# A change to a kernel

A Trainium2 kernel in raw Bass. Each change is traced through the code before it is run; then its result is given, and at the end why.

## The inputs

From the reference program:

~~~python
kernel_name = 'mk_xattn_ffn_d1_seqx_r4_735e3a'
~~~

The reference program's inputs, by name, type and shape:

~~~text
x: float32 [64, 128, 256]
ctx_1024: float32 [64, 128, 256]
mask_Bx1x1xS2_if1: int32 [64, 1, 1, 128]
L0_xattn_Wv: float32 [256, 256]
L0_xattn_bv: float32 [256]
L0_xattn_Wk: float32 [256, 256]
L0_xattn_bk: float32 [256]
L0_xattn_Wq: float32 [256, 256]
L0_xattn_bq: float32 [256]
L0_xattn_Wo: float32 [256, 256]
L0_xattn_bo: float32 [256]
L0_ffn_W1: float32 [256, 1024]
L0_ffn_b1: float32 [1024]
L0_ffn_W2: float32 [1024, 256]
L0_ffn_b2: float32 [256]
~~~

## The kernel

This version passes the check below. Parts that the changes do not touch are left out, as marked.

~~~python
import numpy as np
import concourse.bass as bass
from concourse import mybir
from contextlib import ExitStack
B, S, E, HEADS, F = 64, 128, 256, 16, 1024
D = E // HEADS
P = 128
GB = 2
T = GB * S
GROUPS = B // GB
KT = E // P
FT = F // P
HH = P // D
QUADS = HEADS // 4
EPS = 1e-5
MASKED = float(np.float32(-1e20))
SCORE_SCALE = 1.0 / float(np.sqrt(D))
PAIRS = ((0, 0), (0, 1), (1, 0), (0, 2), (1, 1), (2, 0))
ROWS_PRODUCTS = len(PAIRS) * D
# ... lines 20 to 26 stand in the diff
        self.pair, self.k, self.in_loop = pair, k, in_loop
    def has(self, stage):
        return self.in_loop or 0 <= self.k - LAG[stage] < GROUPS
    def before(self):
        return Step(self.pair, self.k - 1, self.in_loop)
    def parity(self, stage):
        return (self.k - LAG[stage]) % 2
    def group(self, stage):
        return self.pair * 2 + (self.k - LAG[stage])
    def count(self, stage, per, done):
        return self.pair * (2 * per) + (per * (self.k - LAG[stage]) + done)
    def count_alternate(self, stage, per, done):
        return self.pair * per + (per * ((self.k - LAG[stage]) // 2) + done)
def split3(value):
    parts, rest = [], np.float32(value)
    for _ in range(3):
        bits = np.array(rest, np.float32).view(np.uint32).astype(np.uint64)
        bits = ((bits + 0x7FFF + ((bits >> 16) & 1)) & 0xFFFF0000).astype(np.uint32)
        part = bits.view(np.float32)
        parts.append(float(part))
        rest = np.float32(rest - part)
    return parts
def build(nc, x, ctx_t, mask, wq, wk, wv, wo, w1, w2, bq, bk, bv, bo, b1, b2, out):
# ... lines 50 to 52 left out
    out_g = out.rearrange("(g j) p e -> g p j e", j=GB)
    mask_g = mask.rearrange("(g j) a b k -> g (a b) (j k)", j=GB)
    ctx = ExitStack()
    with ctx:
        def sb(name, shape, dt=fp32):
            return ctx.enter_context(nc.sbuf_tensor(name, shape, dt))
        def sem(name):
            return ctx.enter_context(nc.semaphore(name))
# ... lines 61 to 64 left out
        bq_col, bk_col, b1_col = sb("bq_col", [P, KT]), sb("bk_col", [P, KT]), sb("b1_col", [P, FT])
        bv_row, bo_row, b2_row = sb("bv_row", [P, 1, E]), sb("bo_row", [P, 1, E]), sb("b2_row", [P, 1, E])
        ident = sb("ident", [P, P])
        ident_bf = sb("ident_bf", [P, P], bf16)
        minus_half = sb("minus_half", [P, GB])
        x_in = [sb(f"x_in{i}", [P, GB, E]) for i in range(2)]
        n_stats, n_mv = sb("n_stats", [P, GB, 6]), sb("n_mv", [P, GB, 2])
        n_var, n_rstd = sb("n_var", [P, GB]), sb("n_rstd", [P, GB])
        xn = sb("xn", [P, GB, E])
# ... lines 74 to 87 stand in the diff
        probs = sb("probs", [P, HEADS, S])
# ... lines 89 to 95 stand in the diff
        x2T_hi, x2T_lo = sb("x2T_hi", [P, KT, T], f32r), sb("x2T_lo", [P, KT, T], f32r)
        hid = [sb(f"hid{i}", [P, 2, T]) for i in range(2)]
        hid_hi, hid_lo = sb("hid_hi", [P, FT, T], f32r), sb("hid_lo", [P, FT, T], f32r)
        scores = [ctx.enter_context(nc.psum_tensor(f"scores{i}", [P, HEADS // 2, S], fp32)) for i in range(2)]
        attn_ps = ctx.enter_context(nc.psum_tensor("attn_ps", [P, QUADS, S], fp32))
# ... lines 101 to 110 stand in the diff
        ctx_hi_done, ctx_lo_done = sem("ctx_hi_done"), sem("ctx_lo_done")
        q_mm, k_mm, v_mm = sem("q_mm"), sem("k_mm"), sem("v_mm")
        q_out, k_out, q_hi_done, k_hi_done = sem("q_out"), sem("k_out"), sem("q_hi_done"), sem("k_hi_done")
        q_split, k_split, v_done = sem("q_split"), sem("k_split"), sem("v_done")
        q_rows_in, k_rows_in = [sem("q_rows_in0"), sem("q_rows_in1")], [sem("k_rows_in0"), sem("k_rows_in1")]
        scores_mm, max_done, max_split, maxT_mm, max_rows_done = sem("scores_mm"), sem("max_done"), sem("max_split"), sem("maxT_mm"), sem("max_rows_done")
        max_rows_in, shifted_mm, probs_done, attn_mm, attn_out = sem("max_rows_in"), sem("shifted_mm"), sem("probs_done"), sem("attn_mm"), sem("attn_out")
        packed = sem("packed")
        recip_done, attn_norm, attn_split, o_mm = sem("recip_done"), sem("attn_norm"), sem("attn_split"), sem("o_mm")
        res_bias, x2_done, x2_bias_done = sem("res_bias"), sem("x2_done"), sem("x2_bias_done")
        c_bn, c_ag, c_var_done, c_pow = sem("c_bn"), sem("c_ag"), sem("c_var_done"), sem("c_pow")
        x2n_done, x2T_mm, x2T_hi_done, x2T_lo_done = sem("x2n_done"), sem("x2T_mm"), sem("x2T_hi_done"), sem("x2T_lo_done")
        hid_mm, hid_out, hid_hi_done, hid_lo_done = sem("hid_mm"), sem("hid_out"), sem("hid_hi_done"), sem("hid_lo_done")
        f_mm, y_done = sem("f_mm"), sem("y_done")
        act_passed, sp_passed, pool_passed, dve_passed, pe_passed = sem("act_passed"), sem("sp_passed"), sem("pool_passed"), sem("dve_passed"), sem("pe_passed")
        def alone(eng, passed, semaphore, value):
            if isinstance(value, int):
                if value > 0:
                    eng.wait_ge(semaphore, value)
# ... lines 130 to 139 stand in the diff
            here = [(st, f) for f in FILLS[:names.index(name)] if f[2] == me[2] and st.has(f[1])]
            prev, back = st, []
            while not here and not back:
                prev = prev.before()
                if not prev.in_loop and prev.k < 0:
                    return
                back = [(prev, f) for f in FILLS if f[2] == me[2] and prev.has(f[1])]
            at, f = (here or back)[-1]
# ... lines 148 to 160 stand in the diff
        def _(sp):
            def load_group(st):
                group, par = st.group("N"), st.parity("N")
                if st.in_loop or st.k > 1:
# ... lines 165 to 176 left out
            for t, v in ((bq_col, bq), (bk_col, bk), (b1_col, b1)):
                sp.dma_start(t[:, :], v).then_inc(consts_loaded, 16)
            for t, v in ((bv_row, bv), (bo_row, bo), (b2_row, b2)):
                sp.dma_start(t[:, 0, :], v.to_broadcast((P, E))).then_inc(consts_loaded, 16)
            def run_step(st):
# ... lines 182 to 217 stand in the diff
                                     k_parts[:, kp, :, :].rearrange("p a t -> p (a t)")).then_inc(k_rows_in[par], 16)
                if st.has("B"):
# ... lines 220 to 232 stand in the diff
                nc.gpsimd.memset(t[:, :], 0.0).then_inc(ident_zeroed, 1)
            pool.wait_ge(ident_zeroed, 2)
            for t in (ident, ident_bf):
                nc.gpsimd.affine_select(out=t[:, :], in_=t[:, :], compare_op=ALU.not_equal, fill=1.0, base=0,
                                        pattern=[[-1, P]], channel_multiplier=1).then_inc(consts_set, 1)
            pair_of_ones = float(np.array([0x3F803F80], np.uint32).view(np.float32)[0])
# ... lines 239 to 249 stand in the diff
                    if st.k == LAG["C"]:
                        pool.wait_ge(consts_loaded, 6 * 16)
# ... lines 252 to 265 stand in the diff
                    alone(pool, pool_passed, attn_norm, st.count("C", 1, 1))
                    alone(pool, pool_passed, o_mm, st.count("C", 1, 0))
                    nc.gpsimd.tensor_scalar(attn_hi[:, :, :], numer[:, :, :], 1.0, 1.0, ALU.mult,
                                            ALU.mult).then_inc(attn_split, 1)
# ... lines 270 to 364 stand in the diff
                    raw = w_raw[:, c0:c0 + w_cols[n]]
                    dve.wait_ge(w_loaded, 6 * 16)
                    nc.vector.tensor_copy(w_hi[n][:, :], raw).then_inc(w_split_hi, 1)
# ... lines 368 to 370 left out
            def run_step(st):
                def statistics(stage, src, stats, mv, var, bn, ag, var_done):
                    for j in range(GB):
                        nc.vector.bn_stats(stats[:, j, :], src[:, j, :]).then_inc(bn, 1)
                    for j in range(GB):
                        alone(dve, dve_passed, bn, st.count(stage, GB, GB))
                        nc.vector.bn_aggr(mv[:, j, :], stats[:, j, :]).then_inc(ag, 1)
                    dve.wait_ge(ag, st.count(stage, GB, GB))
                    nc.vector.tensor_scalar_add(var[:, :], mv[:, :, 1], EPS).then_inc(var_done, 1)
                def normalise(stage, src, mv, rstd, pow_done, dst, done):
                    alone(dve, dve_passed, pow_done, st.count(stage, 1, 1))
                    for j in range(GB):
                        nc.vector.tensor_scalar(dst[:, j, :], src[:, j, :], mv[:, j, 0:1], rstd[:, j:j + 1],
                                                ALU.subtract, ALU.mult).then_inc(done, 1)
                def maxima(j):
# ... lines 386 to 392 left out
                    dve.wait_ge(max_split, st.count("B", 4 * GB, 4 * j + 1))
                    nc.vector.tensor_tensor(max_rest[:, :], minus_max[:, :], max_parts[:, 0, :], ALU.subtract).then_inc(max_split, 1)
                    dve.wait_ge(max_split, st.count("B", 4 * GB, 4 * j + 2))
# ... lines 396 to 473 stand in the diff
                    split_weights(("wo", "w1", "w2"), 3)
            over_steps(dve, run_step)
        @block.tensor
        def _(pe):
            w = {n: (w_hi[n][:, :].rearrange("p (k m) -> p k m", k=KT if n != "w2" else FT),
                     w_lo[n][:, :].rearrange("p (k m) -> p k m", k=KT if n != "w2" else FT)) for n in w_cols}
            def three_passes(out_ap, lhs, rhs, steps, first=True, last=True):
                runs = [(a, b, k) for k in steps for a, b in ((1, 0), (0, 1), (0, 0))]
                for n, (a, b, k) in enumerate(runs):
                    ins = nc.tensor.matmul(out_ap, lhs(a, k), rhs(b, k), start=first and n == 0,
                                           stop=last and n == len(runs) - 1)
                return ins
            def run_step(st):
                def score_rows(j, rows, done, slot_free):
                    par = st.parity("B")
                    for half in range(2):
                        slot_free(half)
                        for i in range(8):
# ... lines 492 to 494 left out
                            a, b = (qs, ks) if rows == ROWS_MASK else (ks, qs)
                            ins = nc.tensor.matmul(scores[half][:, i, :], a, b, start=True, stop=True)
                        ins.then_inc(done, 1)
                def plain_scores(j):
# ... lines 499 to 505 stand in the diff
                        if st.in_loop or st.k > LAG["B"] or j > 0:
                            pe.wait_ge(probs_done, st.count("B", 2 * GB, 2 * j - 1 + half))
                    score_rows(j, ROWS_MASK, scores_mm, slot_free)
                def max_transpose(j):
                    alone(pe, pe_passed, max_split, st.count("B", 4 * GB, 4 * j + 4))
                    alone(pe, pe_passed, attn_out, st.count("B", GB, j))
                    nc.tensor.transpose(max_ps, max_parts[:, :, :].rearrange("p a h -> p (a h)"),
                                        ident_bf[:, :]).then_inc(maxT_mm, 1)
# ... lines 514 to 518 left out
                def attend(j):
                    par = st.parity("B")
                    pe.wait_ge(probs_done, st.count("B", 2 * GB, 2 * j + 2))
                    pe.wait_ge(v_done, st.count("B", 1, 1))
# ... lines 523 to 620 stand in the diff
    import concourse.bacc as bacc
    from concourse.bass_utils import run_bass_kernel_spmd
    n = {k.replace("L0_xattn_", "").replace("L0_ffn_", ""): np.asarray(v) for k, v in inputs.items()}
    def tiles(w):
# ... lines 625 to 631 stand in the diff
        "mask": n["mask_Bx1x1xS2_if1"],
        "wq": tiles(by_dim(n["Wq"])), "wk": tiles(by_dim(n["Wk"])), "wv": tiles(n["Wv"]), "wo": tiles(wo),
        "w1": tiles(n["W1"]), "w2": tiles(n["W2"]),
# ... lines 635 to 645 left out
~~~

## The check

Each version is built for the chip and then run in the instruction-level simulator with its race detector on. The run must end, and the outputs must be finite and agree with the reference within bounds. A version can fail by a data race, a semaphore race, a deadlock, NaN or inf, wrong values, a read of memory that it has not written, or a refusal by the build. The simulator fills memory that was never written with NaN and refuses most reads of bytes that still belong to an earlier tile. The race detector takes semaphore waits and drains, with what follows from them, as order. Queue order serves between TensorE's matmuls and transposes, except in the row-tile case below; on another engine it does not order a compute instruction's write after an earlier compute instruction's read, whatever the distance. It also counts as data races, when nothing orders them, two engines on one PSUM bank and 32-partition quadrant, reads included; two matmuls from different row tiles of one tiling mode into one bank and quadrant; and two Pool instructions in which different Q7 cores both read or both write the same 16 partitions, the cores being counted from each operand's start partition. A wait on an engine's compute instruction covers its earlier compute instructions. Most reads of SBUF or PSUM bytes last written under another tensor's name are refused, padding included.

## Change 1, to the kernel above

~~~diff
--- before.py
+++ after.py
@@ -20,7 +20,7 @@
 ROWS_MASK = ROWS_PRODUCTS + 3
 ROWS_MAX = ROWS_MASK + 3
 def stage_lags():
-    return {"N": 0, "A": 1, "B": 2, "C": 3, "F": 4}
+    return {"N": 0, "A": 1, "B": 2, "C": 3, "G": 4, "F": 5}
 LAG = stage_lags()
 class Step:
     def __init__(self, pair, k, in_loop):
@@ -74,14 +74,14 @@
         ctx_in = [sb(f"ctx_in{i}", [P, KT, T]) for i in range(2)]
         mask_in = [sb(f"mask_in{i}", [P, T], i32) for i in range(2)]
         keep = sb("keep", [P, T])
-        mask_parts = sb("mask_parts", [1, 3, T], bf16)
+        mask_parts, masked_part = sb("mask_parts", [3, T], bf16), sb("masked_part", [3, 1])
         ctx_hi, ctx_lo = sb("ctx_hi", [P, KT, T], f32r), sb("ctx_lo", [P, KT, T], f32r)
         xnT_hi, xnT_lo = sb("xnT_hi", [P, KT, T], f32r), sb("xnT_lo", [P, KT, T], f32r)
         q_rest, k_rest = sb("q_rest", [P, KT, T]), sb("k_rest", [P, KT, T])
         q_parts, k_parts = sb("q_parts", [P, 3, KT, T], bf16), sb("k_parts", [P, 3, KT, T], bf16)
         q_rows = [sb(f"q_rows{i}", [P, HEADS, T], bf16) for i in range(2)]
         k_rows = [sb(f"k_rows{i}", [P, HEADS, T], bf16) for i in range(2)]
-        v_ones = [sb(f"v_ones{i}", [P, GB, HEADS, 2 * D]) for i in range(2)]
+        v_ones = [sb(f"v_ones{i}", [P, GB, HEADS, D, 2]) for i in range(2)]
         minus_max, max_rest = sb("minus_max", [P, HEADS]), sb("max_rest", [P, HEADS])
         max_parts = sb("max_parts", [P, 3, HEADS], bf16)
         max_rows = sb("max_rows", [3 * HEADS, S], bf16)
@@ -89,7 +89,8 @@
         attn_raw = sb("attn_raw", [P, QUADS, T])
         numer, denom = sb("numer", [P, KT, T]), sb("denom", [P, KT, T])
         attn_hi, attn_lo = sb("attn_hi", [P, KT, T], f32r), sb("attn_lo", [P, KT, T], f32r)
-        x_res, x2, x2_bias = sb("x_res", [P, GB, E]), sb("x2", [P, GB, E]), sb("x2_bias", [P, GB, E])
+        x_res, x2 = sb("x_res", [P, GB, E]), sb("x2", [P, GB, E])
+        x2_bias = [sb(f"x2_bias{i}", [P, GB, E]) for i in range(2)]
         c_stats, c_mv = sb("c_stats", [P, GB, 6]), sb("c_mv", [P, GB, 2])
         c_var, c_rstd = sb("c_var", [P, GB]), sb("c_rstd", [P, GB])
         x2n = sb("x2n", [P, GB, E])
@@ -101,10 +102,10 @@
         bank = {n: ctx.enter_context(nc.psum_tensor(f"bank_{n}", [P, 2, T], fp32)) for n in "ABC"}
         max_ps = attn_ps[:, :, :].rearrange("p a b -> p (a b)").bitcast(bf16)[0:3 * HEADS, 0:S]
         w_loaded, consts_loaded, w_split_hi, w_split = sem("w_loaded"), sem("consts_loaded"), sem("w_split_hi"), sem("w_split")
-        ident_zeroed, consts_set = sem("ident_zeroed"), sem("consts_set")
+        ident_zeroed, consts_set, masked_set = sem("ident_zeroed"), sem("consts_set"), sem("masked_set")
         x_loaded, ctx_loaded = [sem("x_loaded0"), sem("x_loaded1")], [sem("ctx_loaded0"), sem("ctx_loaded1")]
         mask_loaded = [sem("mask_loaded0"), sem("mask_loaded1")]
-        res_loaded, out_stored = sem("res_loaded"), sem("out_stored")
+        res_loaded, out_stored = sem("res_loaded"), [sem("out_stored0"), sem("out_stored1")]
         n_bn, n_ag, n_var_done, n_pow = sem("n_bn"), sem("n_ag"), sem("n_var_done"), sem("n_pow")
         xn_done, xnT_mm, xnT_hi_done, xnT_lo_done = sem("xn_done"), sem("xnT_mm"), sem("xnT_hi_done"), sem("xnT_lo_done")
         keep_done, mask_parts_done = sem("keep_done"), sem("mask_parts_done")
@@ -130,10 +131,11 @@
             else:
                 eng.wait_ge(semaphore, value)
                 eng.sem_inc(passed, 1)
-        FILLS = [("xnT", "A", "C", xnT_lo_done, 1), ("q", "A", "B", q_out, 1), ("f", "F", "A", y_done, 1),
-                 ("k", "A", "C", k_out, 1), ("o", "C", "B", x2_done, 1), ("v", "A", "C", v_done, 1),
-                 ("x2T", "C", "A", x2T_lo_done, 1), ("h0", "C", "B", hid_out, 4), ("h1", "C", "C", hid_out, 4),
-                 ("h2", "C", "A", hid_out, 4), ("h3", "C", "B", hid_out, 4)]
+        FILLS = [("x2T", "G", "B", x2T_lo_done, 1), ("xnT", "A", "C", xnT_lo_done, 1), ("q", "A", "B", q_out, 1),
+                 ("k", "A", "C", k_out, 1), ("h0", "G", "A", hid_out, 4), ("h1", "G", "B", hid_out, 4),
+                 ("h2", "G", "C", hid_out, 4), ("h3", "G", "A", hid_out, 4), ("v", "A", "B", v_done, 1),
+                 ("o", "C", "C", x2_done, 1), ("f", "G", "A", y_done, 1)]
+        BANK_OF = {name: bank[b] for name, _, b, _, _ in FILLS}
         def bank_free(eng, st, name):
             names = [f[0] for f in FILLS]
             me = FILLS[names.index(name)]
@@ -148,13 +150,13 @@
             done = 1 if f[4] == 1 else int(f[0][1:]) + 1
             eng.wait_ge(f[3], at.count(f[1], f[4], done))
         def over_steps(eng, run_step):
-            full = LAG["F"]
-            for k in range(full):
+            first = LAG["F"] + (GROUPS - LAG["F"]) % 2
+            for k in range(first):
                 run_step(Step(0, k, False))
-            with eng.Fori(0, (GROUPS - full) // 2) as pair:
-                run_step(Step(pair, full, True))
-                run_step(Step(pair, full + 1, True))
-            for k in range(GROUPS, GROUPS + full):
+            with eng.Fori(0, (GROUPS - first) // 2) as pair:
+                run_step(Step(pair, first, True))
+                run_step(Step(pair, first + 1, True))
+            for k in range(GROUPS, GROUPS + LAG["F"]):
                 run_step(Step(0, k, False))
         block = ctx.enter_context(nc.Block())
         @block.sync
@@ -182,36 +184,22 @@
                 if st.has("N") and (st.in_loop or st.k > 0):
                     load_group(st)
                 if st.has("C"):
-                    if st.in_loop or st.k > LAG["C"]:
-                        alone(sp, sp_passed, x2_done, st.count("C", 1, 0))
+                    alone(sp, sp_passed, x2_done, st.count("C", 1, 0))
                     sp.dma_start(x_res[:, :, :], x_g[st.group("C")]).then_inc(res_loaded, 16)
+                if st.has("F"):
+                    alone(sp, sp_passed, y_done, st.count("F", 1, 1))
+                    sp.dma_start(out_g[st.group("F")], x2_bias[st.parity("F")][:, :, :]).then_inc(out_stored[st.parity("F")], 16)
                 if st.has("A"):
                     par = st.parity("A")
                     if st.in_loop or st.k > LAG["A"] + 1:
                         alone(sp, sp_passed, shifted_mm, st.count("B", 2 * GB, 0))
                     alone(sp, sp_passed, mask_parts_done, st.count("A", 1, 1))
-                    for r in range(3):
-                        sp.dma_start(k_rows[par][ROWS_PRODUCTS + r:ROWS_PRODUCTS + r + 1, :, :],
-                                     mask_parts[0:1, r:r + 1, :].to_broadcast((1, HEADS, T))).then_inc(k_rows_in[par], 16)
-                def max_rows_to_queries(j):
-                    par = st.parity("B")
-                    alone(sp, sp_passed, max_rows_done, st.count("B", GB, j + 1))
-                    sp.dma_start(q_rows[par][ROWS_MASK:ROWS_MAX, :, j * S:(j + 1) * S],
-                                 max_rows[:, :]).then_inc(max_rows_in, 16)
-                if st.has("B"):
-                    max_rows_to_queries(0)
-                if st.has("A"):
-                    par = st.parity("A")
+                    sp.dma_start(k_rows[par][ROWS_PRODUCTS:ROWS_MASK, :, :],
+                                 mask_parts[:, :].unsqueeze(1).to_broadcast((3, HEADS, T))).then_inc(k_rows_in[par], 16)
                     alone(sp, sp_passed, q_split, st.count("A", 3, 3))
                     for n, (qp, _) in enumerate(PAIRS):
                         sp.dma_start(q_rows[par][n * D:(n + 1) * D, :, :].rearrange("d h t -> d (h t)"),
                                      q_parts[:, qp, :, :].rearrange("p a t -> p (a t)")).then_inc(q_rows_in[par], 16)
-                if st.has("B"):
-                    max_rows_to_queries(1)
-                if st.has("F"):
-                    alone(sp, sp_passed, y_done, st.count("F", 1, 1))
-                    sp.dma_start(out_g[st.group("F")], x2_bias[:, :, :]).then_inc(out_stored, 16)
-                if st.has("A"):
                     alone(sp, sp_passed, k_split, st.count("A", 3, 3))
                     for n, (_, kp) in enumerate(PAIRS):
                         sp.dma_start(k_rows[par][n * D:(n + 1) * D, :, :].rearrange("d h t -> d (h t)"),
@@ -220,13 +208,11 @@
                     alone(sp, sp_passed, attn_out, st.count("B", GB, GB))
                     if st.has("C"):
                         alone(sp, sp_passed, attn_split, st.count("C", 2, 2))
-                    for r in range(4):
-                        for half, dst in ((0, numer), (1, denom)):
-                            p0 = 32 * r + D * half
-                            sp.dma_start(dst[64 * (r % 2):64 * (r % 2) + 64, r // 2, :],
-                                         attn_raw[p0:p0 + D, :, :]).then_inc(packed, 16)
+                    for half, dst in ((0, numer), (1, denom)):
+                        sp.dma_start(dst[:, :, :], attn_raw[half::2, :, :]).then_inc(packed, 16)
             over_steps(sp, run_step)
-            sp.wait_ge(out_stored, 16 * GROUPS)
+            for stored in out_stored:
+                sp.wait_ge(stored, 16 * GROUPS // 2)
         @block.gpsimd
         def _(pool):
             for t in (ident, ident_bf):
@@ -239,11 +225,18 @@
             fills = [(minus_half[:, :], -0.5)]
             for i in range(2):
                 fills += [(q_rows[i][96:128, :, :].bitcast(fp32), pair_of_ones),
-                          (k_rows[i][96:128, :, :].bitcast(fp32), pair_of_ones), (v_ones[i][:, :, :, :], 1.0)]
+                          (k_rows[i][96:128, :, :].bitcast(fp32), pair_of_ones), (v_ones[i][:, :, :, :, :], 1.0)]
             for done, (dst, value) in enumerate(fills):
                 pool.wait_ge(consts_set, 2 + done)
                 nc.gpsimd.memset(dst, value).then_inc(consts_set, 1)
             pool.wait_ge(consts_set, 9)
+            def split_in_three(st, hi_done, done, parts, rest):
+                alone(pool, pool_passed, hi_done, st.count("A", 1, 1))
+                nc.gpsimd.tensor_tensor(rest[:, :, :], rest[:, :, :], parts[:, 0, :, :], ALU.subtract).then_inc(done, 1)
+                alone(pool, pool_passed, done, st.count("A", 3, 1))
+                nc.gpsimd.tensor_scalar(parts[:, 1, :, :], rest[:, :, :], 1.0, 1.0, ALU.mult, ALU.mult).then_inc(done, 1)
+                alone(pool, pool_passed, done, st.count("A", 3, 2))
+                nc.gpsimd.tensor_tensor(parts[:, 2, :, :], rest[:, :, :], parts[:, 1, :, :], ALU.subtract).then_inc(done, 1)
             def run_step(st):
                 if st.has("C"):
                     alone(pool, pool_passed, res_loaded, st.count("C", 16, 16))
@@ -252,14 +245,8 @@
                     nc.gpsimd.tensor_tensor(x_res[:, :, :], x_res[:, :, :], bo_row[:, :, :].to_broadcast((P, GB, E)),
                                             ALU.add).then_inc(res_bias, 1)
                 if st.has("A"):
-                    par = st.parity("A")
-                    alone(pool, pool_passed, ctx_loaded[par], st.count_alternate("A", 16, 16))
-                    alone(pool, pool_passed, v_mm, st.count("A", 1, 0))
-                    nc.gpsimd.tensor_scalar(ctx_hi[:, :, :], ctx_in[par][:, :, :], 1.0, 1.0, ALU.mult,
-                                            ALU.mult).then_inc(ctx_hi_done, 1)
-                    alone(pool, pool_passed, ctx_hi_done, st.count("A", 1, 1))
-                    nc.gpsimd.tensor_tensor(ctx_lo[:, :, :], ctx_in[par][:, :, :], ctx_hi[:, :, :].bitcast(fp32),
-                                            ALU.subtract).then_inc(ctx_lo_done, 1)
+                    split_in_three(st, q_hi_done, q_split, q_parts, q_rest)
+                    split_in_three(st, k_hi_done, k_split, k_parts, k_rest)
                 if st.has("C"):
                     alone(pool, pool_passed, recip_done, st.count("C", 1, 1))
                     nc.gpsimd.tensor_tensor(numer[:, :, :], numer[:, :, :], denom[:, :, :], ALU.mult).then_inc(attn_norm, 1)
@@ -270,95 +257,111 @@
                     alone(pool, pool_passed, attn_split, st.count("C", 2, 1))
                     nc.gpsimd.tensor_tensor(attn_lo[:, :, :], numer[:, :, :], attn_hi[:, :, :].bitcast(fp32),
                                             ALU.subtract).then_inc(attn_split, 1)
-                if st.has("A"):
-                    for hi_done, done, parts, rest, rows_in in ((q_hi_done, q_split, q_parts, q_rest, q_rows_in),
-                                                                (k_hi_done, k_split, k_parts, k_rest, k_rows_in)):
-                        alone(pool, pool_passed, hi_done, st.count("A", 1, 1))
-                        nc.gpsimd.tensor_tensor(rest[:, :, :], rest[:, :, :], parts[:, 0, :, :],
-                                                ALU.subtract).then_inc(done, 1)
-                        alone(pool, pool_passed, done, st.count("A", 3, 1))
-                        nc.gpsimd.tensor_scalar(parts[:, 1, :, :], rest[:, :, :], 1.0, 1.0, ALU.mult,
-                                                ALU.mult).then_inc(done, 1)
-                        alone(pool, pool_passed, done, st.count("A", 3, 2))
-                        nc.gpsimd.tensor_tensor(parts[:, 2, :, :], rest[:, :, :], parts[:, 1, :, :],
-                                                ALU.subtract).then_inc(done, 1)
+                if st.has("N"):
+                    alone(pool, pool_passed, n_var_done, st.count("N", 1, 1))
+                    nc.gpsimd.tensor_tensor(n_rstd[:, :], n_var[:, :], minus_half[:, :], ALU.pow).then_inc(n_pow, 1)
+                    par = st.parity("N")
+                    alone(pool, pool_passed, ctx_loaded[par], st.count_alternate("N", 16, 16))
+                    alone(pool, pool_passed, v_mm, st.count("N", 1, 0))
+                    nc.gpsimd.tensor_scalar(ctx_hi[:, :, :], ctx_in[par][:, :, :], 1.0, 1.0, ALU.mult,
+                                            ALU.mult).then_inc(ctx_hi_done, 1)
+                    alone(pool, pool_passed, ctx_hi_done, st.count("N", 1, 1))
+                    nc.gpsimd.tensor_tensor(ctx_lo[:, :, :], ctx_in[par][:, :, :], ctx_hi[:, :, :].bitcast(fp32),
+                                            ALU.subtract).then_inc(ctx_lo_done, 1)
                 if st.has("C"):
                     alone(pool, pool_passed, c_var_done, st.count("C", 1, 1))
                     nc.gpsimd.tensor_tensor(c_rstd[:, :], c_var[:, :], minus_half[:, :], ALU.pow).then_inc(c_pow, 1)
-                    if st.in_loop or st.k > LAG["C"]:
-                        alone(pool, pool_passed, out_stored, st.count("C", 16, 0))
-                    nc.gpsimd.tensor_tensor(x2_bias[:, :, :], x2[:, :, :], b2_row[:, :, :].to_broadcast((P, GB, E)),
-                                            ALU.add).then_inc(x2_bias_done, 1)
-                if st.has("N"):
-                    alone(pool, pool_passed, n_var_done, st.count("N", 1, 1))
-                    nc.gpsimd.tensor_tensor(n_rstd[:, :], n_var[:, :], minus_half[:, :], ALU.pow).then_inc(n_pow, 1)
+                    if st.has("F"):
+                        alone(pool, pool_passed, out_stored[st.parity("F")], st.count_alternate("F", 16, 16))
+                    nc.gpsimd.tensor_tensor(x2_bias[st.parity("C")][:, :, :], x2[:, :, :],
+                                            b2_row[:, :, :].to_broadcast((P, GB, E)), ALU.add).then_inc(x2_bias_done, 1)
             over_steps(pool, run_step)
         @block.scalar
         def _(act):
             def run_step(st):
-                def transposed_hi(stage, mm, bank_name, hi, done, used, used_count):
+                def transposed_hi(stage, name, mm, hi, done, used, used_count):
                     alone(act, act_passed, mm, st.count(stage, 1, 1))
                     alone(act, act_passed, used, used_count)
-                    nc.scalar.activation(hi[:, :, :], bank[bank_name][:, :, :], ACT.Copy).then_inc(done, 1)
-                def exps(j):
-                    for half in range(2):
-                        alone(act, act_passed, shifted_mm, st.count("B", 2 * GB, 2 * j + half + 1))
-                        alone(act, act_passed, attn_mm, st.count("B", GB, j))
-                        nc.scalar.activation(probs[:, half * 8:half * 8 + 8, :], scores[half][:, :, :], ACT.Exp,
-                                             scale=SCORE_SCALE).then_inc(probs_done, 1)
+                    nc.scalar.activation(hi[:, :, :], BANK_OF[name][:, :, :], ACT.Copy).then_inc(done, 1)
+                def max_rows_out(j):
+                    alone(act, act_passed, maxT_mm, st.count("B", GB, j + 1))
+                    alone(act, act_passed, max_rows_in, st.count("B", 16 * GB, 16 * j))
+                    nc.scalar.activation(max_rows[:, :], max_ps, ACT.Copy).then_inc(max_rows_done, 1)
+                    alone(act, act_passed, max_rows_done, st.count("B", GB, j + 1))
+                    act.dma_start(q_rows[st.parity("B")][ROWS_MASK:ROWS_MAX, :, j * S:(j + 1) * S],
+                                  max_rows[:, :]).then_inc(max_rows_in, 16)
+                def exps(j, half):
+                    alone(act, act_passed, shifted_mm, st.count("B", 2 * GB, 2 * j + half + 1))
+                    alone(act, act_passed, attn_mm, st.count("B", GB, j))
+                    nc.scalar.activation(probs[:, half * 8:half * 8 + 8, :], scores[half][:, :, :], ACT.Exp,
+                                         scale=SCORE_SCALE).then_inc(probs_done, 1)
                 def attn_evac(j):
                     alone(act, act_passed, attn_mm, st.count("B", GB, j + 1))
                     if j == 0:
-                        alone(act, act_passed, packed, st.count("B", 128, 0))
+                        alone(act, act_passed, packed, st.count("B", 32, 0))
                     nc.scalar.activation(attn_raw[:, :, j * S:(j + 1) * S], attn_ps[:, :, :], ACT.Copy).then_inc(attn_out, 1)
                 def hidden(i):
-                    alone(act, act_passed, hid_mm, st.count("C", 4, i + 1))
-                    alone(act, act_passed, hid_lo_done, st.count("C", 4, i - 1))
+                    alone(act, act_passed, hid_mm, st.count("G", 4, i + 1))
+                    alone(act, act_passed, hid_lo_done, st.count("G", 4, i - 1))
                     for u in range(2):
                         f = 2 * i + u
-                        ins = nc.scalar.activation(hid[i % 2][:, u, :], bank["BCAB"[i]][:, u, :], ACT.Relu,
+                        ins = nc.scalar.activation(hid[i % 2][:, u, :], BANK_OF[f"h{i}"][:, u, :], ACT.Relu,
                                                    bias=b1_col[:, f:f + 1])
                     ins.then_inc(hid_out, 1)
-                    alone(act, act_passed, hid_out, st.count("C", 4, i + 1))
-                    alone(act, act_passed, f_mm, st.count("C", 1, 0))
+                    alone(act, act_passed, hid_out, st.count("G", 4, i + 1))
+                    alone(act, act_passed, f_mm, st.count("G", 1, 0))
                     nc.scalar.activation(hid_hi[:, 2 * i:2 * i + 2, :], hid[i % 2][:, :, :], ACT.Copy).then_inc(hid_hi_done, 1)
-                if st.has("A"):
-                    transposed_hi("A", xnT_mm, "C", xnT_hi, xnT_hi_done, q_mm, st.count("A", 1, 0))
+                def queries_out():
                     if st.k == LAG["A"]:
                         act.wait_ge(consts_loaded, 6 * 16)
                     alone(act, act_passed, q_mm, st.count("A", 1, 1))
                     alone(act, act_passed, q_split, st.count("A", 3, 0))
                     for t in range(KT):
-                        ins = nc.scalar.activation(q_rest[:, t, :], bank["B"][:, t, :], ACT.Identity, bias=bq_col[:, t:t + 1])
+                        ins = nc.scalar.activation(q_rest[:, t, :], BANK_OF["q"][:, t, :], ACT.Identity, bias=bq_col[:, t:t + 1])
                     ins.then_inc(q_out, 1)
                     alone(act, act_passed, q_out, st.count("A", 1, 1))
+                    top_part(q_rest, q_parts, q_rows_in, 96, q_hi_done)
+                def top_part(rest, parts, rows_in, per, done):
                     if st.in_loop or st.k > LAG["A"]:
                         last = st.before()
-                        alone(act, act_passed, q_rows_in[last.parity("A")], last.count_alternate("A", 96, 96))
-                    nc.scalar.activation(q_parts[:, 0, :, :], q_rest[:, :, :], ACT.Copy).then_inc(q_hi_done, 1)
+                        alone(act, act_passed, rows_in[last.parity("A")], last.count_alternate("A", per, per))
+                    nc.scalar.activation(parts[:, 0, :, :], rest[:, :, :], ACT.Copy).then_inc(done, 1)
+                if st.has("G"):
+                    transposed_hi("G", "x2T", x2T_mm, x2T_hi, x2T_hi_done, hid_mm, st.count("G", 4, 0))
+                if st.has("A"):
+                    transposed_hi("A", "xnT", xnT_mm, xnT_hi, xnT_hi_done, q_mm, st.count("A", 1, 0))
+                if st.has("B"):
+                    max_rows_out(0)
+                if st.has("A"):
+                    queries_out()
+                if st.has("B"):
+                    exps(0, 0)
+                if st.has("A"):
                     alone(act, act_passed, k_out, st.count("A", 1, 1))
-                    if st.in_loop or st.k > LAG["A"]:
-                        last = st.before()
-                        alone(act, act_passed, k_rows_in[last.parity("A")], last.count_alternate("A", 144, 144))
-                    nc.scalar.activation(k_parts[:, 0, :, :], k_rest[:, :, :], ACT.Copy).then_inc(k_hi_done, 1)
-                if st.has("B"):
-                    exps(0)
+                    top_part(k_rest, k_parts, k_rows_in, 112, k_hi_done)
+                if st.has("B"):
+                    exps(0, 1)
+                if st.has("G"):
+                    hidden(0)
+                    hidden(1)
+                if st.has("B"):
                     attn_evac(0)
-                if st.has("C"):
-                    transposed_hi("C", x2T_mm, "A", x2T_hi, x2T_hi_done, hid_mm, st.count("C", 4, 0))
-                    hidden(0)
-                if st.has("B"):
-                    exps(1)
-                if st.has("C"):
-                    hidden(1)
-                if st.has("B"):
-                    attn_evac(1)
-                if st.has("C"):
+                if st.has("G"):
                     hidden(2)
                     hidden(3)
+                if st.has("B"):
+                    max_rows_out(1)
+                    exps(1, 0)
+                    exps(1, 1)
+                    attn_evac(1)
             over_steps(act, run_step)
         @block.vector
         def _(dve):
+            for n, r in enumerate((2, 1, 0)):
+                if n:
+                    dve.wait_ge(masked_set, n)
+                nc.vector.memset(masked_part[0:r + 1, :], split3(MASKED)[r]).then_inc(masked_set, 1)
+            dve.wait_ge(masked_set, 3)
             def split_weights(names, n_done):
                 for n in names:
                     c0 = sum(list(w_cols.values())[:list(w_cols).index(n)])
@@ -396,78 +399,85 @@
                     nc.vector.tensor_copy(max_parts[:, 1, :], max_rest[:, :]).then_inc(max_split, 1)
                     dve.wait_ge(max_split, st.count("B", 4 * GB, 4 * j + 3))
                     nc.vector.tensor_tensor(max_parts[:, 2, :], max_rest[:, :], max_parts[:, 1, :], ALU.subtract).then_inc(max_split, 1)
-                    dve.wait_ge(maxT_mm, st.count("B", GB, j + 1))
-                    alone(dve, dve_passed, max_rows_in, st.count("B", 16 * GB, 16 * j))
-                    nc.vector.tensor_copy(max_rows[:, :], max_ps).then_inc(max_rows_done, 1)
-                def transposed_lo(stage, bank_name, hi, lo, hi_done, done):
+                def transposed_lo(stage, name, hi, lo, hi_done, done):
                     alone(dve, dve_passed, hi_done, st.count(stage, 1, 1))
-                    nc.vector.tensor_tensor(lo[:, :, :], bank[bank_name][:, :, :], hi[:, :, :].bitcast(fp32),
+                    nc.vector.tensor_tensor(lo[:, :, :], BANK_OF[name][:, :, :], hi[:, :, :].bitcast(fp32),
                                             ALU.subtract).then_inc(done, 1)
                 def hidden_lo(i):
-                    alone(dve, dve_passed, hid_hi_done, st.count("C", 4, i + 1))
+                    alone(dve, dve_passed, hid_hi_done, st.count("G", 4, i + 1))
                     nc.vector.tensor_tensor(hid_lo[:, 2 * i:2 * i + 2, :], hid[i % 2][:, :, :],
                                             hid_hi[:, 2 * i:2 * i + 2, :].bitcast(fp32), ALU.subtract).then_inc(hid_lo_done, 1)
-                if st.has("A"):
-                    transposed_lo("A", "C", xnT_hi, xnT_lo, xnT_hi_done, xnT_lo_done)
+                def mask_out():
                     par = st.parity("A")
                     alone(dve, dve_passed, mask_loaded[par], st.count_alternate("A", 16, 16))
                     nc.vector.tensor_scalar(keep[:, :], mask_in[par][:, :], 0.0, None, ALU.not_equal).then_inc(keep_done, 1)
                     if st.in_loop or st.k > LAG["A"]:
                         last = st.before()
-                        alone(dve, dve_passed, k_rows_in[last.parity("A")], last.count_alternate("A", 144, 144))
-                    for r, part in enumerate(split3(MASKED)):
-                        ins = nc.vector.tensor_scalar(mask_parts[:, r, :], mask_in[par][0:1, :], 0.0, part,
-                                                      ALU.is_equal, ALU.mult)
-                    ins.then_inc(mask_parts_done, 1)
-                if st.has("B"):
-                    maxima(0)
-                if st.has("A"):
+                        alone(dve, dve_passed, k_rows_in[last.parity("A")], last.count_alternate("A", 112, 112))
+                    nc.vector.tensor_scalar(mask_parts[:, :], mask_in[par][0:3, :], 0.0, masked_part[:, 0:1],
+                                            ALU.is_equal, ALU.mult).then_inc(mask_parts_done, 1)
+                def keys_out():
                     alone(dve, dve_passed, k_mm, st.count("A", 1, 1))
                     alone(dve, dve_passed, keep_done, st.count("A", 1, 1))
                     alone(dve, dve_passed, k_split, st.count("A", 3, 0))
                     if st.k == LAG["A"]:
                         dve.wait_ge(consts_loaded, 6 * 16)
                     for t in range(KT):
-                        ins = nc.vector.scalar_tensor_tensor(out=k_rest[:, t, :], in0=bank["C"][:, t, :],
+                        ins = nc.vector.scalar_tensor_tensor(out=k_rest[:, t, :], in0=BANK_OF["k"][:, t, :],
                                                              scalar=bk_col[:, t:t + 1], in1=keep[:, :],
                                                              op0=ALU.add, op1=ALU.mult)
                     ins.then_inc(k_out, 1)
-                if st.has("C"):
-                    alone(dve, dve_passed, packed, st.count("C", 128, 128))
-                    nc.vector.reciprocal(denom[:, :, :], denom[:, :, :]).then_inc(recip_done, 1)
-                if st.has("A"):
+                def values_out():
                     alone(dve, dve_passed, v_mm, st.count("A", 1, 1))
                     for j in range(GB):
                         ins = nc.vector.tensor_tensor(
-                            v_ones[par][:, j, :, 0:D], bank["C"][:, j, :].rearrange("p (h d) -> p h d", d=D),
+                            v_ones[st.parity("A")][:, j, :, :, 0], BANK_OF["v"][:, j, :].rearrange("p (h d) -> p h d", d=D),
                             bv_row[:, 0, :].rearrange("p (h d) -> p h d", d=D), ALU.add)
                     ins.then_inc(v_done, 1)
+                if st.has("B"):
+                    maxima(0)
+                if st.has("G"):
+                    transposed_lo("G", "x2T", x2T_hi, x2T_lo, x2T_hi_done, x2T_lo_done)
+                if st.has("A"):
+                    transposed_lo("A", "xnT", xnT_hi, xnT_lo, xnT_hi_done, xnT_lo_done)
+                    mask_out()
+                if st.has("F"):
+                    alone(dve, dve_passed, f_mm, st.count("F", 1, 1))
+                    alone(dve, dve_passed, x2_bias_done, st.count("F", 1, 1))
+                    y = x2_bias[st.parity("F")]
+                    nc.vector.tensor_tensor(y[:, :, :], BANK_OF["f"][:, :, :], y[:, :, :], ALU.add).then_inc(y_done, 1)
+                if st.has("N"):
+                    par = st.parity("N")
+                    alone(dve, dve_passed, x_loaded[par], st.count_alternate("N", 16, 16))
+                    statistics("N", x_in[par], n_stats, n_mv, n_var, n_bn, n_ag, n_var_done)
+                if st.has("A"):
+                    keys_out()
+                if st.has("C"):
+                    alone(dve, dve_passed, packed, st.count("C", 32, 32))
+                    nc.vector.reciprocal(denom[:, :, :], denom[:, :, :]).then_inc(recip_done, 1)
+                if st.has("G"):
+                    hidden_lo(0)
+                    hidden_lo(1)
+                if st.has("B"):
+                    maxima(1)
+                if st.has("G"):
+                    hidden_lo(2)
+                    hidden_lo(3)
+                if st.has("A"):
+                    values_out()
                 if st.has("C"):
                     alone(dve, dve_passed, o_mm, st.count("C", 1, 1))
                     alone(dve, dve_passed, res_bias, st.count("C", 1, 1))
                     alone(dve, dve_passed, x2_bias_done, st.count("C", 1, 0))
-                    nc.vector.tensor_tensor(x2[:, :, :], bank["B"][:, :, :], x_res[:, :, :], ALU.add).then_inc(x2_done, 1)
+                    nc.vector.tensor_tensor(x2[:, :, :], BANK_OF["o"][:, :, :], x_res[:, :, :], ALU.add).then_inc(x2_done, 1)
                     alone(dve, dve_passed, x2_done, st.count("C", 1, 1))
                     statistics("C", x2, c_stats, c_mv, c_var, c_bn, c_ag, c_var_done)
-                if st.has("B"):
-                    maxima(1)
+                if st.has("N"):
+                    alone(dve, dve_passed, xnT_mm, st.count("N", 1, 0))
+                    normalise("N", x_in[st.parity("N")], n_mv, n_rstd, n_pow, xn, xn_done)
                 if st.has("C"):
                     alone(dve, dve_passed, x2T_mm, st.count("C", 1, 0))
                     normalise("C", x2, c_mv, c_rstd, c_pow, x2n, x2n_done)
-                if st.has("F"):
-                    alone(dve, dve_passed, f_mm, st.count("F", 1, 1))
-                    alone(dve, dve_passed, x2_bias_done, st.count("F", 1, 1))
-                    nc.vector.tensor_tensor(x2_bias[:, :, :], bank["A"][:, :, :], x2_bias[:, :, :], ALU.add).then_inc(y_done, 1)
-                if st.has("C"):
-                    transposed_lo("C", "A", x2T_hi, x2T_lo, x2T_hi_done, x2T_lo_done)
-                    for i in range(4):
-                        hidden_lo(i)
-                if st.has("N"):
-                    par = st.parity("N")
-                    alone(dve, dve_passed, x_loaded[par], st.count_alternate("N", 16, 16))
-                    statistics("N", x_in[par], n_stats, n_mv, n_var, n_bn, n_ag, n_var_done)
-                    alone(dve, dve_passed, xnT_mm, st.count("N", 1, 0))
-                    normalise("N", x_in[par], n_mv, n_rstd, n_pow, xn, xn_done)
                 if not st.in_loop and st.k == 0:
                     split_weights(("wq", "wk", "wv"), 0)
                 if not st.in_loop and st.k == 1:
@@ -499,7 +509,7 @@
                     if j == 0:
                         par = st.parity("B")
                         pe.wait_ge(q_rows_in[par], st.count_alternate("B", 96, 96))
-                        pe.wait_ge(k_rows_in[par], st.count_alternate("B", 144, 144))
+                        pe.wait_ge(k_rows_in[par], st.count_alternate("B", 112, 112))
                         if st.k == LAG["B"]:
                             pe.wait_ge(consts_set, 9)
                     def slot_free(half):
@@ -523,98 +533,102 @@
                     for quad in range(QUADS):
                         for r in range(4):
                             h = 4 * quad + r
-                            ins = nc.tensor.matmul(attn_ps[32 * r:32 * r + 32, quad, :], v_ones[par][:, j, h, :],
+                            ins = nc.tensor.matmul(attn_ps[32 * r:32 * r + 32, quad, :],
+                                                   v_ones[par][:, j, h, :, :].rearrange("p d a -> p (d a)"),
                                                    probs[:, h, :], start=True, stop=True)
                     ins.then_inc(attn_mm, 1)
-                def transposes(stage, name, bank_name, src, src_done, mm):
+                def transposes(stage, name, src, src_done, mm):
                     bank_free(pe, st, name)
                     pe.wait_ge(src_done, st.count(stage, GB, GB))
                     for t in range(KT):
                         for j in range(GB):
-                            ins = nc.tensor.transpose(bank[bank_name][:, t, j * S:(j + 1) * S],
+                            ins = nc.tensor.transpose(BANK_OF[name][:, t, j * S:(j + 1) * S],
                                                       src[:, j, t * P:(t + 1) * P], ident[:, :])
                     ins.then_inc(mm, 1)
                 def project(name, w_name, hi, lo, mm):
                     bank_free(pe, st, name)
                     for t in range(KT):
-                        ins = three_passes(bank["B" if name == "q" else "C"][:, t, :],
+                        ins = three_passes(BANK_OF[name][:, t, :],
                                            lambda a, k: w[w_name][a][:, k, t * P:(t + 1) * P],
                                            lambda b, k: (hi, lo)[b][:, k, :], range(KT))
                     ins.then_inc(mm, 1)
-                def rows_out(name, bank_name, pair, w_name, mm):
+                def rows_out(name, pair, w_name, mm):
                     bank_free(pe, st, name)
                     for j in range(GB):
-                        ins = three_passes(bank[bank_name][:, j, :],
+                        ins = three_passes(BANK_OF[name][:, j, :],
                                            lambda a, k: pair[a][:, k, j * S:(j + 1) * S],
                                            lambda b, k: w[w_name][b][:, k, :], range(KT))
                     ins.then_inc(mm, 1)
-                def second_product(j, half):
+                def second_product(stage, j, half):
                     steps = range(half * FT // 2, (half + 1) * FT // 2)
-                    if j == 0 and half == 0:
-                        bank_free(pe, st, "f")
-                        pe.wait_ge(hid_lo_done, st.count("F", 4, 4))
-                    ins = three_passes(bank["A"][:, j, :], lambda a, k: (hid_hi, hid_lo)[a][:, k, j * S:(j + 1) * S],
+                    if j == 0:
+                        if half == 0:
+                            bank_free(pe, st, "f")
+                        pe.wait_ge(hid_lo_done, st.count(stage, 4, 2 * half + 2))
+                    ins = three_passes(BANK_OF["f"][:, j, :], lambda a, k: (hid_hi, hid_lo)[a][:, k, j * S:(j + 1) * S],
                                        lambda b, k: w["w2"][b][:, k, :], steps, half == 0, half == 1)
                     if j == GB - 1 and half == 1:
                         ins.then_inc(f_mm, 1)
                 def first_product(i):
                     bank_free(pe, st, f"h{i}")
+                    if i == 0:
+                        pe.wait_ge(x2T_lo_done, st.count("G", 1, 1))
                     for u in range(2):
                         f = 2 * i + u
-                        ins = three_passes(bank["BCAB"[i]][:, u, :], lambda a, k: w["w1"][a][:, k, f * P:(f + 1) * P],
+                        ins = three_passes(BANK_OF[f"h{i}"][:, u, :], lambda a, k: w["w1"][a][:, k, f * P:(f + 1) * P],
                                            lambda b, k: (x2T_hi, x2T_lo)[b][:, k, :], range(KT))
                     ins.then_inc(hid_mm, 1)
-                a, b, c, f = st.has("A"), st.has("B"), st.has("C"), st.has("F")
+                a, b, c, g, f = st.has("A"), st.has("B"), st.has("C"), st.has("G"), st.has("F")
                 if b:
                     plain_scores(0)
+                if f:
+                    second_product("F", 1, 0)
+                if g:
+                    transposes("G", "x2T", x2n, x2n_done, x2T_mm)
                 if a:
                     if st.k == LAG["A"]:
                         pe.wait_ge(w_split, 3)
                         pe.wait_ge(consts_set, 9)
-                    transposes("A", "xnT", "C", xn, xn_done, xnT_mm)
+                    transposes("A", "xnT", xn, xn_done, xnT_mm)
                 if f:
-                    second_product(0, 0)
+                    second_product("F", 1, 1)
+                if b:
+                    max_transpose(0)
                 if a:
                     pe.wait_ge(xnT_lo_done, st.count("A", 1, 1))
                     project("q", "wq", xnT_hi, xnT_lo, q_mm)
-                if b:
-                    max_transpose(0)
-                if f:
-                    second_product(0, 1)
-                if a:
                     pe.wait_ge(ctx_lo_done, st.count("A", 1, 1))
                     project("k", "wk", ctx_hi, ctx_lo, k_mm)
                 if b:
                     shifted_scores(0)
-                if f:
-                    second_product(1, 0)
+                if g:
+                    if st.k == LAG["G"]:
+                        pe.wait_ge(w_split, 6)
+                    first_product(0)
+                    first_product(1)
                 if b:
                     attend(0)
                     plain_scores(1)
+                if g:
+                    first_product(2)
+                    first_product(3)
                 if a:
-                    rows_out("v", "C", (ctx_hi, ctx_lo), "wv", v_mm)
+                    rows_out("v", (ctx_hi, ctx_lo), "wv", v_mm)
+                if b:
+                    max_transpose(1)
                 if c:
                     if st.k == LAG["C"]:
                         pe.wait_ge(w_split, 6)
                     pe.wait_ge(attn_split, st.count("C", 2, 2))
-                    rows_out("o", "B", (attn_hi, attn_lo), "wo", o_mm)
-                if b:
-                    max_transpose(1)
-                if f:
-                    second_product(1, 1)
-                if c:
-                    transposes("C", "x2T", "A", x2n, x2n_done, x2T_mm)
-                    pe.wait_ge(x2T_lo_done, st.count("C", 1, 1))
-                    first_product(0)
+                    rows_out("o", (attn_hi, attn_lo), "wo", o_mm)
+                if g:
+                    second_product("G", 0, 0)
                 if b:
                     shifted_scores(1)
-                if c:
-                    first_product(1)
-                    first_product(2)
+                if g:
+                    second_product("G", 0, 1)
                 if b:
                     attend(1)
-                if c:
-                    first_product(3)
             over_steps(pe, run_step)
 _INS = ["x", "ctx_t", "mask", "wq", "wk", "wv", "wo", "w1", "w2", "bq", "bk", "bv", "bo", "b1", "b2"]
 def kernel(**inputs):
@@ -625,7 +639,7 @@
         return w.reshape(w.shape[0] // P, P, w.shape[1]).transpose(1, 0, 2).reshape(P, -1)
     def by_dim(w):
         return w.reshape(w.shape[0], HH, KT, D).transpose(0, 2, 3, 1).reshape(w.shape[0], E)
-    wo = n["Wo"].reshape(QUADS, KT, 2, D, E).transpose(1, 2, 3, 0, 4).reshape(E, E)
+    wo = n["Wo"].reshape(2, KT, 4, D, E).transpose(1, 2, 3, 0, 4).reshape(E, E)
     arrays = {
         "x": n["x"],
         "ctx_t": n["ctx_1024"].reshape(GROUPS, GB, S, KT, P).transpose(0, 4, 3, 1, 2).reshape(GROUPS, P, KT, T),
~~~

### Trace

1. Hunks in order.
 - Lags: new stage G at lag 4, F moves to 5.
 - Buffers: `mask_parts` becomes [3, T], `masked_part` is new, `v_ones` is interleaved [D, 2], `x2_bias` is doubled.
 - Semaphores: `masked_set` is new and `out_stored` is one per slot.
 - `FILLS`/`BANK_OF`: new assignment of banks A, B, C.
 - `over_steps`: new prologue length.
 - SP: max-row DMAs leave, the store moves earlier, one mask DMA replaces three, two packing DMAs replace eight.
 - Pool: splits move earlier, the ctx split moves to stage N.
 - ACT: takes the max-row copy and its DMA; reordered.
 - DVE: `masked_part` memsets, `maxima` loses its copy, reordered.
 - PE: reordered, waits of 144 become 112, f runs across two steps.
 - Host: `wo` permuted.

2. Loop bounds. GROUPS = 32. `first` = 5 + 27 % 2 = 6; the loop runs 13 pairs, steps 6..31; the tail runs 32..36. Step 6 has N=6, A=5, B=4, C=3, G=2, F=1, and F at step 36 is group 31. Every stage sees 32 groups. Each pair covers two steps, so the parity of each step in the loop body is constant.

3. Do the bank fills match PE order? In a full step PE writes: x2T(B), xnT(C), q(B), k(C), h0(A), h1(B), h2(C), h3(A), v(B), o(C), f(A). That is the order of `FILLS`. Step 10: x2T waits for `v_done` of step 9; xnT for `x2_done` of step 9; q for `x2T_lo_done`; k for `xnT_lo_done`; h0 for y of the f begun in step 9; h1 for `q_out`; h2 for `k_out`; h3 for `hid_out` 1; v for `hid_out` 2; o for `hid_out` 3; f for `hid_out` 4. At step 1, `before()` runs below zero and returns. At step 33, with no A, h2 goes back to o of step 32. Each named semaphore is incremented by the last reader.

4. Does f survive being split over two steps? Row j=0 completes as (0,0),(0,1) in stage G; j=1 is computed in the next step as (1,0),(1,1). The PSUM page of the Trainium skill says a starting matmul clears written-bits over its whole 2 KiB bank. Bank A holds both rows, but row 0 is complete when row 1 starts, and nothing else fills A in between. The next `hid_hi` write waits for `f_mm` at `st.count("G", 1, 0)`, issued by `second_product("F", 1, 1)`. The j=1 reads rest on the earlier wait for `hid_lo_done` 4.

5. `maxima` lost `dve.wait_ge(maxT_mm, ...)`. Can DVE overwrite `max_parts` while PE transposes it? `maxima(1)` needs scores from `plain_scores(1)`, and that follows `max_transpose(0)` on PE; `maxima(0)` of the next step likewise follows `max_transpose(1)`. The producer count in `slot_free` and the later `max_split` chain rest on scores already produced. The exact scores wait is in lines 386 to 392, left out, but maxima cannot be computed without it. On ACT, `max_rows` is rewritten only after `max_rows_in` reaches 16*j more, and the DMA is issued after `max_rows_done`. One DMA is in flight on that semaphore.

6. `masked_part`: memsets of [0:3], [0:2], [0:1] with parts 2, 1, 0, with waits 1, 2 and a final 3. Row r ends with part r. Each row of `mask_parts` is therefore the same values as the old row r. The DMA to `k_rows[96:99]` repeats the source over 16 heads, which the DMA page permits for a source. Count: 16 + 6*16 = 112, used in DVE, ACT and PE. The memset of rows 96:128 precedes it through `consts_set` 9, PE's xnT, ACT, and DVE's `transposed_lo` before `mask_out`.

7. Packing. Attention row 32r + 2d + a; `attn_raw[half::2]` gives 64 rows i = 16r + d, each 4*256 elements. Both sides hold 65,536 elements; the destination rows hold 512. Flat order puts quad q at p = 2i + q // 2, kt = q % 2. Head h = 4q + r = 8*(q // 2) + 4*kt + r. `wo` is reshaped (2, KT, 4, D, E) and transposed to (kt, r, d, q // 2), the same order as p = 32r + 2d + q // 2. Unequal shapes with equal counts already occur in the `q_rows` DMA. The partition step of 2 is in dim 0, where the DMA page takes the partition from. `packed` counts are 32 everywhere: two DMAs of 16.

8. `v_ones`: values go to [..., 0], ones stay at [..., 1] from the Pool memset; the view "p (d a)" is contiguous, 32 columns. The overwrite in slot par waits for `v_mm`, which follows step k-1's `attend` on PE.

9. ctx in stage N. At step k Pool waits `v_mm` >= k, so groups 0..k-1 are multiplied before `ctx_hi` is overwritten; PE's k projection at step k waits for group k-1, split in step k-1. Can this block? `n_pow` is issued ahead of the `v_mm` wait, and v needs nothing that Pool does later in that step. No cycle.

10. `x2_bias` slots: C at k-3 and F at k-5 have equal parity. Pool waits `out_stored[par]` at `count_alternate("F", 16, 16)`: step 7 waits for 32 on slot 0, the store of group 2 issued earlier that step by SP. The final wait is 256 per slot, 16 groups each.

11. Deadlock over the order in a full step. ACT: x2T, xnT, max rows 0, q, exps(0,0), k top, exps(0,1), hidden 0-1, evac 0, hidden 2-3, max rows 1, exps(1), evac 1. PE issues k before `shifted_scores(0)`, which feeds exps(0,0). `hidden(2)` needs `hidden_lo(0)`, ahead of `maxima(1)` on DVE. `maxima(1)` needs `plain_scores(1)`, needing only exps(0). `max_transpose(1)` needs evac 0. `second_product("G", 0, 1)` needs `hidden_lo(3)`, after `maxima(1)`. SP's store needs y, which precedes keys on DVE, and needs no SP work of this step before it. No loop appears.

12. Write after read on DVE itself. `n_mv` is rewritten after `transposed_lo("A")`, whose chain passes through `xn_done`; `c_mv` after the x2T chain; `keep` after `xnT_hi_done`, behind ACT's `k_out` wait of the previous step. `x2n` waits for `x2T_mm`.

13. Space: `x2_bias` adds 2 KiB and `mask_parts` gives back 1 KiB. The weight buffers are in lines left out, so no exact total can be formed. The net growth is small.

14. Weighing. No step ends in a fault. The riskiest new access is the packing read `attn_raw[half::2]` with its regrouping, closed by the permutation `reshape(2, KT, 4, D, E).transpose(1, 2, 3, 0, 4)`. What is left is builder acceptance of that strided DMA and of the unsqueezed broadcast. The forecast is a pass.

Verdict before the run: it passes the check (chance of passing: 82 in 100).

### Result

The version passed the check.

## Why change 1 passed

A near version failed with a semaphore race:

~~~text
SemaphoreRace: SP (I-402) increments semaphore 114:out_stored from 464 to 480 and is not ordered after Pool (I-758)'s wait for it >= 464, which can be met by SP (I-394) (incremented it to 464) and also by this update: on hardware the wait may pass after either.
~~~

From that version to this one:

~~~diff
--- before.py
+++ after.py
@@ -106,5 +106,5 @@
         x_loaded, ctx_loaded = [sem("x_loaded0"), sem("x_loaded1")], [sem("ctx_loaded0"), sem("ctx_loaded1")]
         mask_loaded = [sem("mask_loaded0"), sem("mask_loaded1")]
-        res_loaded, out_stored = sem("res_loaded"), sem("out_stored")
+        res_loaded, out_stored = sem("res_loaded"), [sem("out_stored0"), sem("out_stored1")]
         n_bn, n_ag, n_var_done, n_pow = sem("n_bn"), sem("n_ag"), sem("n_var_done"), sem("n_pow")
         xn_done, xnT_mm, xnT_hi_done, xnT_lo_done = sem("xn_done"), sem("xnT_mm"), sem("xnT_hi_done"), sem("xnT_lo_done")
@@ -189,5 +189,5 @@
                 if st.has("F"):
                     alone(sp, sp_passed, y_done, st.count("F", 1, 1))
-                    sp.dma_start(out_g[st.group("F")], x2_bias[st.parity("F")][:, :, :]).then_inc(out_stored, 16)
+                    sp.dma_start(out_g[st.group("F")], x2_bias[st.parity("F")][:, :, :]).then_inc(out_stored[st.parity("F")], 16)
                 if st.has("A"):
                     par = st.parity("A")
@@ -212,5 +212,6 @@
                         sp.dma_start(dst[:, :, :], attn_raw[half::2, :, :]).then_inc(packed, 16)
             over_steps(sp, run_step)
-            sp.wait_ge(out_stored, 16 * GROUPS)
+            for stored in out_stored:
+                sp.wait_ge(stored, 16 * GROUPS // 2)
         @block.gpsimd
         def _(pool):
@@ -272,5 +273,5 @@
                     nc.gpsimd.tensor_tensor(c_rstd[:, :], c_var[:, :], minus_half[:, :], ALU.pow).then_inc(c_pow, 1)
                     if st.has("F"):
-                        alone(pool, pool_passed, out_stored, st.count("F", 16, 16))
+                        alone(pool, pool_passed, out_stored[st.parity("F")], st.count_alternate("F", 16, 16))
                     nc.gpsimd.tensor_tensor(x2_bias[st.parity("C")][:, :, :], x2[:, :, :],
                                             b2_row[:, :, :].to_broadcast((P, GB, E)), ALU.add).then_inc(x2_bias_done, 1)
~~~

The riskiest place is the pair of `x2_bias` buffers, which lets one output store start while Pool has not yet passed its wait for the one before.

In the near version all stores incremented one `out_stored`. A Pool wait of 464 is 29 stores, so step 33, waiting for group 28's store. The next store, group 29 at step 34, takes the other buffer. SP holds it back by `y_done` 30, and DVE's y waits for `x2_bias_done` 30, which Pool gave at step 32. Nothing there follows Pool's wait of step 33 or the increment to 464, so the increment from 464 to 480 could also meet it. The message says this; the step numbers are counted from the code.

With `out_stored[st.parity("F")]`, the next increment on that semaphore is group 30's store at step 35. Its y waits for `x2_bias_done` 31, and Pool makes that increment at step 33 after its wait: `x2_bias[st.parity("C")]` is written just behind it. So wait, bias, y and store form a chain.

The rule is the message's: an increment that could also meet a wait must be ordered after it, or after the increments that the wait counted. The DMA page of the Trainium skill agrees: one semaphore per in-flight slot, not one per stream. What the near version would do on a chip was not run.

The trace in hindsight. The forecast was right. Step 10 came nearest: it checked the parity, the value 32 at step 7 and the final 256 per slot, all correct. It did not ask whether the next increment on a slot follows Pool's wait, which is what separates this version from the near one.

Step 11 is false in `plain_scores(1)`, "needing only exps(0)": on PE it also stands behind `first_product(0)`, `first_product(1)` and `attend(0)`, so also behind `y_done` and `x2T_lo_done`. The absence of a loop stands.

Step 5 guessed the scores wait in left-out lines. The pass settles the two doubts of step 14: the strided packing DMA and the unsqueezed broadcast.

To carry over. When a buffer stored by DMA is doubled, check that the next increment on its completion semaphore is ordered after each wait on it, or after the increments that the wait counts; here one semaphore per slot gave that order through the buffer's next fill.
